# A change to a kernel

A Trainium2 kernel in raw Bass. Each change is traced through the code before it is run; then its result is given, and at the end why.

## The inputs

From the reference program:

~~~python
kernel_name = 'mk_gnn_resnorm_d4_gnn_r16_a645b5'
~~~

The reference program's inputs, by name, type and shape:

~~~text
x: float32 [3125, 64]
src: int32 [100000]
dst: int32 [100000]
edge_attr_4: float32 [100000, 4]
edge_type_9: int32 [100000]
node_vec: float32 [3125]
L0_gnn_Wq: float32 [64, 64]
L0_gnn_bq: float32 [64]
L0_gnn_Wk: float32 [64, 64]
L0_gnn_bk: float32 [64]
L0_gnn_Wv: float32 [64, 64]
L0_gnn_bv: float32 [64]
L0_gnn_Wo: float32 [64, 64]
L0_gnn_bo: float32 [64]
L0_gnn_Wf: float32 [64, 64]
L0_gnn_bf: float32 [64]
L0_gnn_gamma: float32 [64]
L0_gnn_beta: float32 [64]
L1_gnn_W: float32 [64, 64]
L1_gnn_We: float32 [3, 64]
L1_gnn_be: float32 [64]
L1_gnn_Wpre: float32 [192, 64]
L1_gnn_bpre: float32 [64]
L1_gnn_Wpost: float32 [832, 64]
L1_gnn_bpost: float32 [64]
L1_gnn_Wih: float32 [64, 192]
L1_gnn_bih: float32 [192]
L1_gnn_Whh: float32 [64, 192]
L1_gnn_bhh: float32 [192]
L2_gnn_W1a: float32 [64, 128]
L2_gnn_b1a: float32 [128]
L2_gnn_W1b: float32 [128, 128]
L2_gnn_b1b: float32 [128]
L2_gnn_W2a: float32 [128, 128]
L2_gnn_b2a: float32 [128]
L2_gnn_W2b: float32 [128, 128]
L2_gnn_b2b: float32 [128]
L2_gnn_Wlin: float32 [128, 64]
L2_gnn_blin: float32 [64]
L3_gnn_weights: float32 [3, 18, 64, 64]
L3_gnn_biases: float32 [3, 18, 64]
~~~

## The kernel

This version passes the check below. Parts that the changes do not touch are left out, as marked.

~~~python
from contextlib import ExitStack, nullcontext
import concourse.bass as bass
from concourse import mybir
F32 = mybir.dt.float32
BF16 = mybir.dt.bfloat16
I32 = mybir.dt.int32
I16 = mybir.dt.int16
U8 = mybir.dt.uint8
ALU = mybir.AluOpType
ACT = mybir.ActivationFunctionType
X_AXIS = mybir.AxisListType.X
P = 128
N, E, C, R = 3125, 100000, 64, 9
NB = 25
NP = NB * P
NV = N // NB
HEADS, HD = 4, 16
SLOTS = 16
REC = 6
EP, EW = 80, 1250
ROW = 125
NROW = E // ROW
NSTAGE = 2
STEPS = 6400
SP_ = STEPS // P
HI = 25
GW = 512
DIGITS = (0, 3, 8, 11, 16, 19, 22)
BINS = 64
BIG = 1.0e30
EPS = 1e-5
KV = 2 * C + 3
LREC = 8 * SLOTS
GBUF = SLOTS * KV
OWN = 3 * C + 3
GROUPS = [list(range(g, min(g + 4, NB))) for g in range(0, NB, 4)]
PAIRS = [list(range(g, min(g + 2, NB))) for g in range(0, NB, 2)]
def build(nc, a, out):
    dram = lambda name, shape, dt=F32: nc.dram_tensor(name, shape, dt, kind="Internal").ap()
# ... lines 40 to 55 left out
    with ExitStack() as ctx:
        sb = lambda name, shape, dt=F32: ctx.enter_context(nc.sbuf_tensor(name, shape, dt))
        sem = lambda name: ctx.enter_context(nc.semaphore(name))
        arena = sb("arena", [P, 26600])
        def at(off, parts, *shape, dt=F32):
            n = 1
            for s in shape:
                n *= s
            v = arena[0:parts, off:off + n]
            if dt != F32:
                v = v.bitcast(dt)
            if len(shape) == 2:
                v = v.rearrange("p (a b) -> p a b", b=shape[1])
            if len(shape) == 3:
                v = v.rearrange("p (a b c) -> p a b c", b=shape[1], c=shape[2])
            return v
# ... lines 72 to 87 left out
        G = [at(0, P, SLOTS, KV), at(GBUF, P, SLOTS, KV)]
# ... lines 89 to 227 left out
        tp = ctx.enter_context(nc.psum_tensor("tp", [P, 2, 512], F32))
        mm = ctx.enter_context(nc.psum_tensor("mm", [P, 2, 512], F32))
        l3 = ctx.enter_context(nc.psum_tensor("l3", [P, 3, 512], F32))
        hist = ctx.enter_context(nc.psum_tensor("hist", [P, 512], F32))
# ... lines 232 to 256 left out
        cnt_in = sem("cnt_in")
        l3_full, l3_used, final_done, final_out = (sem(n) for n in ("l3_full", "l3_used", "final_done", "final_out"))
        ones_back = sem("ones_back")
        l3_usedA, counts_ready, prod_summed = sem("l3_usedA"), sem("counts_ready"), sem("prod_summed")
# ... lines 261 to 288 left out
            def __init__(self, name, windows):
                if windows:
                    self.win_ready = sem(name + "_win_ready")
                    self.rec_landed = [sem(f"{name}_rec_landed{u}") for u in range(2)]
                    self.rec_used = sem(name + "_rec_used")
                self.rows_landed = [sem(f"{name}_rows_landed{u}") for u in range(2)]
                self.free = sem(name + "_free")
        LOOP0, LOOP1, LOOP2, LOOP3 = (Gather(f"loop{n}", n != 1) for n in range(4))
        def aligned(engine, begin, end):
            return nc.Fori(begin, end, engines=bass.OrderedEngineSet([engine.engine]),
                           head_slot={engine.engine: 0})
        block = ctx.enter_context(nc.Block())
        NCONST = 13
        NW = 42
        TP_H1 = 8 * len(GROUPS) + 1
        HALVES = [GROUPS[0:3], GROUPS[3:]]
        W1T = T2[0:C, 1100:1100 + C]
        MM_MLP = [2 + 2 * len(GROUPS) + 3 * len(PAIRS), 2 + 4 * len(GROUPS) + 3 * len(PAIRS)]
        NG = len(GROUPS)
        LAG = 8
        CHUNKS = [GROUPS[0:2], GROUPS[2:4], GROUPS[4:]]
        CHUNK_PAIRS = [PAIRS[0:4], PAIRS[4:8], PAIRS[8:]]
        MM_AGG = [MM_MLP[0] - 20 + k for k in (0, 2, 8)]
        MM_GRU = [MM_MLP[0] - 20 + k for k in (4, 11, 15)]
        FIRST = 3
# ... lines 314 to 324 left out
        WMAX = 64 * (NB - 1) + 32 + SLOTS
# ... lines 326 to 338 left out
        S = lambda k: small[:, k, :]
        SI = lambda k: smallI[:, k, :]
        def bc(ap2, n):
            return ap2.unsqueeze(2).to_broadcast([ap2.shape[0], ap2.shape[1], n])
        def bm(ap2, n):
            return ap2.unsqueeze(1).to_broadcast([ap2.shape[0], n, ap2.shape[1]])
# ... lines 345 to 404 left out
            def lin_rows(i, u):
                return lin_tab[u][bass.ds(i, 1)].rearrange("a p n -> (a p) n")
            def load_index(i, u):
                dma(lin[u][:, 0], lin_rows(i, u)[:, 0:SLOTS]).then_inc(index_in[u], 16)
            def load_attrs(i, u):
                dma(lin[u][:, 1:].rearrange("p k s -> p (k s)"), lin_rows(i, u)[:, SLOTS:]).then_inc(attrs_in[u], 16)
# ... lines 411 to 417 left out
            def load_step(i, u):
                sp.wait_ge(index_used, 2 * i + u + 1)
                load_index(i + 1, u)
                sp.wait_ge(hmin_ready, 2 * i + u + 2)
                load_attrs(i + 1, u)
# ... lines 423 to 444 left out
        def _(pool):
# ... lines 446 to 454 left out
            pool.memset(ones[:], 1.0).then_inc(consts, 1)
            pool.memset(triI[:], 0.0)
            pool.memset(triE[:], 0.0)
            pool.memset(triU[:], 0.0)
            pool.iota(binI[:], pattern=[[1, BINS + 1]], base=0, channel_multiplier=0).then_inc(consts, 1)
            pool.memset(zrow[:], 0.0).then_inc(consts, 1)
            pool.wait_ge(consts, 9)
            pool.drain()
            pool.affine_select(out=ident[:], in_=ident[:], compare_op=ALU.not_equal, fill=1.0, base=0,
                               pattern=[[-1, P]], channel_multiplier=1).then_inc(consts, 1)
            pool.affine_select(out=triI[:], in_=triI[:], compare_op=ALU.is_gt, fill=1.0, base=0,
                               pattern=[[-1, NB]], channel_multiplier=1).then_inc(consts, 1)
            pool.affine_select(out=triE[:], in_=triE[:], compare_op=ALU.is_ge, fill=1.0, base=0,
                               pattern=[[-1, NB]], channel_multiplier=1).then_inc(consts, 1)
            pool.affine_select(out=triU[:], in_=triU[:], compare_op=ALU.is_ge, fill=1.0, base=0,
                               pattern=[[-1, P]], channel_multiplier=1).then_inc(consts, 1)
            offs = bass.IndirectOffsetOnAxis
            def gather(dst, table, index):
                return pool.indirect_dma_start(dst, None, table, offs(ap=index, axis=0))
            def scatter(table, index, src, **kw):
                return pool.indirect_dma_start(table, offs(ap=index, axis=0), src, None, **kw)
            pool.wait_ge(unsorted_known, 1)
            flag = pool.value_load(unsorted[0:1, 0:1], min_val=0, max_val=1)
            with pool.If(flag > 0):
                pool.wait_ge(ptr_set, 16)
                for m, step in ((behind_m, -1), (before_m, 1)):
                    pool.affine_select(out=m, in_=m, compare_op=ALU.is_ge, fill=1.0, base=0,
                                       pattern=[[step, EP]], channel_multiplier=-step).then_inc(sort_masks, 1)
                ptr_rows = ptr_tab.rearrange("(n a) -> n a", a=1)
                with pool.Fori(0, EW) as i:
                    pool.wait_ge(column_ready, i + 1)
                    pool.sem_inc(pool_steps, 1)
                    gather(ptr_f[0:EP], ptr_rows, colD).then_inc(ptr_in, 16)
                    pool.wait_ge(pos_ready, i + 1)
                    pool.sem_inc(pool_steps, 1)
                    scatter(ptr_rows, ptr_i, next_f[0:EP], bounds_check=NP - 1, oob_is_err=False).then_inc(sort_out, 16)
                    scatter(sorted_dst, pos_i, colD).then_inc(sort_out, 16)
                    scatter(sorted_rec, pos_i, recC).then_inc(sort_out, 16)
            pool.wait_ge(dst_out, 16)
            dst_rows = dst_tab.rearrange("(t n) -> t n", n=ROW)
            for b in range(NB):
                pool.wait_ge(row_index, b // 5 + 1)
                gather(dstrow[:, b], dst_rows, SI(0)[:, b:b + 1]).then_inc(row_in[b // 5], 16)
            pool.iota(colI, pattern=[[1, GW]], base=0, channel_multiplier=0,
                      allow_small_or_imprecise_dtypes=True).then_inc(col_ready, 1)
            pool.wait_ge(w_spread, 1)
            pool.affine_select(out=Wslots[:], in_=Wslots[:], compare_op=ALU.is_ge, fill=0.0, base=0,
                               pattern=[[-3, SLOTS], [0, C]], channel_multiplier=1)
            pool.drain()
            pool.affine_select(out=Wslots[:], in_=Wslots[:], compare_op=ALU.is_ge, fill=0.0, base=2,
                               pattern=[[3, SLOTS], [0, C]], channel_multiplier=-1).then_inc(w_diag, 1)
            pool.wait_ge(plan_done, RANKS)
            for b in range(NB):
                scatter(own_tab, SI(3)[:, b:b + 1], ownN[:, b]).then_inc(info_out, 16)
            for k in range(NSTAGE):
                pool.wait_ge(stage_out[k], 16 * len(PAIRS[k::NSTAGE]))
            pool.wait_ge(rec_out, 32)
            def gather_loop(L, buf, table):
                pairs = pool.value_load(totI[0:1, 0:1], min_val=HI + 1, max_val=STEPS // 2 - 8)
                pool.wait_ge(L.win_ready, 1)
                gather(rec[0][:].rearrange("p s c -> p (s c)"), rec_tab, win[0][:]).then_inc(L.rec_landed[0], 16)
                with aligned(pool, 0, pairs) as i:
                    for u in range(2):
                        word = pool.value_load(stepW[0:1, bass.ds(2 * i + u, 1)], min_val=0, max_val=WMAX)
                        left = word & 31
                        pool.wait_ge(L.rec_landed[u], 16 * (i + 1))
                        pool.wait_ge(L.free, 2 * i + u + 1)
                        pool.sem_inc(pool_steps, 1)
                        for s in range(SLOTS):
                            if s == SLOTS // 2:
                                pool.wait_ge(L.win_ready, 2 * i + u + 2)
                                pool.wait_ge(L.rec_used, 2 * i + u + 1)
                                pool.sem_inc(pool_steps, 1)
                                gather(rec[1 - u][:].rearrange("p s c -> p (s c)"), rec_tab,
                                       win[1 - u][:]).then_inc(L.rec_landed[1 - u], 16)
                            with (pool.If(left >= s + 1) if s else nullcontext()):
                                gather(buf[u][:, s], table, rec[u][:, s, 0:1]).then_inc(L.rows_landed[u], 16)
                pool.wait_ge(L.rec_landed[0], 16 * (pairs + 1))
                pool.sem_inc(pool_steps, 1)
            pool.wait_ge(steps_in, 16)
            pool.wait_ge(codes_out, 16)
            gather_loop(LOOP0, G, kv_tab)
            pool.wait_ge(b_out, 16 * len(PAIRS))
            pairs = pool.value_load(totI[0:1, 0:1], min_val=HI + 1, max_val=STEPS // 2 - 8)
            with aligned(pool, 0, pairs) as i:
                for u in range(2):
                    word = pool.value_load(stepW[0:1, bass.ds(2 * i + u, 1)], min_val=0, max_val=WMAX)
                    left = word & 31
                    pool.wait_ge(index_in[u], 16 * (i + 1))
                    pool.wait_ge(LOOP1.free, 2 * i + u + 1)
                    pool.sem_inc(pool_steps, 1)
                    for s in range(SLOTS):
                        with (pool.If(left >= s + 1) if s else nullcontext()):
                            gather(G1[u][:, s], b_tab, row_of[u][:, s:s + 1]).then_inc(LOOP1.rows_landed[u], 16)
            pool.wait_ge(x_done, X2)
            big = pool.value_load(totI[0:1, 2:3], min_val=0, max_val=1)
            with pool.If(big > 0):
                for b in range(NB):
                    scatter(x2_tab, infoR[:, b, 0:1], xN[:, b]).then_inc(x2_out, 16)
                pool.wait_ge(x2_out, 16 * NB)
                gather_loop(LOOP2, G1, x2_tab)
                pool.wait_ge(tp_evac, TP_H1)
                for b in range(NB):
                    scatter(h1_tab, infoR[:, b, 0:1], h1R[:, b]).then_inc(h1_out, 16)
                pool.wait_ge(h1_out, 16 * NB)
                gather_loop(LOOP3, G3, h1_tab)
            pool.wait_ge(hist_out, 16)
            for b in range(NB):
                gather(cntR[:, b, 0], cnt_tab, infoR[:, b, 0:1]).then_inc(cnt_in, 16)
            for b in range(NB):
                pool.wait_ge(final_done, b // 4 + 1)
                scatter(out, infoR[:, b, 0:1], sumL3[:, b], bounds_check=N - 1, oob_is_err=False).then_inc(
                    final_out, 16)
            pool.wait_ge(final_out, 16 * NB)
        @block.tensor
        def _(pe):
            ring = {"tp": 0, "mm": 0}
            def transpose_group(aps):
                k = ring["tp"]
                if k >= 2:
                    pe.wait_ge(tp_evac, k - 1)
                for j, ap in enumerate(aps):
                    last = pe.transpose(tp[0:ap.shape[1], k % 2, j * P:(j + 1) * P], ap, ident[:])
                last.then_inc(tp_full, 1)
                ring["tp"] = k + 1
            def transpose_all(src, w=None):
                for g in GROUPS:
                    transpose_group([src(b) for b in g])
                pe.wait_ge(tp_evac, ring["tp"])
            def product_group(parts):
                k = ring["mm"]
                if k >= 2:
                    pe.wait_ge(mm_evac, k - 1)
                for rows, cols, terms in parts:
                    for t, (l, r) in enumerate(terms):
                        last = pe.matmul(mm[0:rows, k % 2, cols[0]:cols[1]], l, r,
                                         start=(t == 0), stop=(t == len(terms) - 1))
                last.then_inc(mm_full, 1)
                ring["mm"] = k + 1
            cols = lambda b: slice(b * P, (b + 1) * P)
            pe.wait_ge(consts, NCONST)
            pe.wait_ge(descents_found, 1)
            pe.matmul(l3[:, 2, 0:2], ones[0:EP, :], descents, start=True, stop=True).then_inc(descents_summed, 1)
            pe.wait_ge(unsorted_known, 1)
            flag = pe.value_load(unsorted[0:1, 0:1], min_val=0, max_val=1)
            with pe.If(flag > 0):
                with pe.Fori(0, EW) as i:
                    pe.wait_ge(column_ready, i + 1)
                    pe.matmul(l3[:, 2, 0:P], colF.to_broadcast([P, P]), ident[:], start=True, stop=True).then_inc(
                        column_spread, 1)
            pe.wait_ge(consts, NCONST)
            pe.wait_ge(pads_clear, 1)
            pe.wait_ge(x_in, 32)
            transpose_all(lambda b: xN[:, b])
            pe.wait_ge(w_in, 16 * NW)
            for pair in PAIRS:
                product_group([(P, (4 * C * j, 4 * C * (j + 1)), [(T1[0:C + 1, cols(b)], Wkvqf[:])])
                               for j, b in enumerate(pair)])
            k = ring["tp"]
            pe.wait_ge(tp_evac, k - 1)
            pe.transpose(tp[0:C, k % 2, 0:C], W1[:], ident[0:C, 0:C]).then_inc(tp_full, 1)
            ring["tp"] = k + 1
            pe.wait_ge(edge_full, 1)
            pe.wait_ge(we_spread, 1)
            product_group([(P, (C * j, C * (j + 1)), [(WeB[:, j], Wedge[:])]) for j in range(4)]
                          + [(P, (4 * C, 4 * C + 1), [(ones[0:NV, :], lsum[0:NV, 0:1])]),
                             (3 * SLOTS, (5 * C, 6 * C), [(WeR[:].rearrange("p s k -> p (s k)"), Wedge[:])])])
            pe.wait_ge(tp_evac, ring["tp"])
            product_group([(C, (0, 3 * C), [(W1T, Wabm[0:C])])])
            pe.wait_ge(plan_done, STARTS)
            pe.matmul(l3[0:P - 1, 1, 0:1], ident[:, 1:P], S(START_)[:, 0:1], start=True, stop=True).then_inc(
                plan_sums, 1)
            pe.wait_ge(plan_done, BINNED)
            pe.matmul(l3[:, 2, 0:BINS], triU[:], own_bin[:], start=True, stop=False)
            pe.matmul(l3[:, 2, 0:BINS], ones[:], reach[:, 1:], start=False, stop=True).then_inc(plan_sums, 1)
            pe.wait_ge(plan_done, MAXIMA)
            pe.transpose(l3[0:NB, 0, 0:P], S(BLKMAX_), ident[:]).then_inc(plan_sums, 1)
            pe.wait_ge(plan_done, ROUNDS)
            pe.matmul(l3[:, 1, 0:NB], bcast[:, 0], triI[:], start=True, stop=True)
            pe.matmul(l3[:, 1, NB:2 * NB], bcast[:, 0], triE[:], start=True, stop=True)
            pe.matmul(l3[:, 1, 2 * NB:3 * NB], bcast[:, 1], ident[0:NB, 0:NB], start=True, stop=True).then_inc(
                plan_sums, 1)
            def clear_counts():
                pe.matmul(l3[:, 0, :], zerosb[:, 0:P], zerosb[:], start=True, stop=True)
            def count_slots(hot):
                for j in range(4):
                    last = pe.matmul(l3[:, 0, :], identB[:], hot[:, j], start=False, stop=True, skip_group_check=True)
                return last
            def transpose_counts(done):
                pe.wait_ge(at_ready, done)
                pe.wait_ge(a_copied, done)
                for c in range(GW // P):
                    last = pe.transpose(tp[:, 0, c * P:(c + 1) * P], packed[:, c * P:(c + 1) * P], ident[:])
                last.then_inc(at_full, 1)
            pe.wait_ge(tp_evac, ring["tp"])
            pe.wait_ge(mm_evac, ring["mm"])
            pe.wait_ge(steps_in, 16)
            pe.wait_ge(oh_ready, 1)
            pe.wait_ge(hist_oh, 1)
            pe.matmul(hist[:, 0:NB * R], zerosb[:, 0:P], zerosb[:, 0:NB * R], start=True, stop=True)
            clear_counts()
            def count_types(n, g, u):
                pe.wait_ge(hist_oh, g + 2)
                for j in range(8):
                    last = pe.matmul(hist[:, 0:NB * R], oh_lo[:, u, :, j], oh_hi[n][u][:, :, j],
                                     start=False, stop=True, skip_group_check=True)
                last.then_inc(hist_mm, 1)
            pe.drain().then_inc(at_full, 1)
            pairs = pe.value_load(totI[0:1, 0:1], min_val=HI + 1, max_val=STEPS // 2 - 8)
            def step0(i, u, with_hist):
                if True:
                    word = pe.value_load(stepW[0:1, bass.ds(2 * i + u, 1)], min_val=0, max_val=WMAX)
                    new = word & 32
                    pe.wait_ge(ohA_ready, 2 * i + u + 1)
                    count_slots(onehotA).then_inc(ohA_summed, 1)
                    with pe.If(new > 0):
                        pe.wait_ge(a_copied, finished(word))
                        clear_counts()
                    for q in range(3):
                        pe.wait_ge(oh_ready, 6 * i + 3 * u + q + 2)
                        count_slots(onehot[:, (u + q) % 2]).then_inc(oh_summed, 1)
# ... lines 676 to 728 left out
            def transpose_sums(c):
                pe.wait_ge(sums_done, AGG + c)
                for h in range(2):
                    for g in CHUNKS[c]:
                        transpose_group([agg[:, b, 2 * h:2 * h + 2].rearrange("p a c -> p (a c)") for b in g])
            def mix_sums(c):
                pe.wait_ge(tp_evac, ring["tp"])
                pe.wait_ge(mm_evac, ring["mm"])
                lo = CHUNKS[c][0][0]
                for g in CHUNKS[c]:
                    product_group([(P, (P * j, P * (j + 1)),
                                    [(aggT[h][:, cols(b - lo)], Wagg[:, h].rearrange("p a c -> p (a c)"))
                                     for h in range(2)])
                                   for j, b in enumerate(g)])
            def transpose_out(c):
                pe.wait_ge(sums_done, OUT + c)
                for g in CHUNKS[c]:
                    transpose_group([sR[:, b] for b in g])
# ... lines 747 to 770 left out
            def conv_begin(c, b):
                n = NB * c + b
                depth = len(conv_banks[c])
                pe.wait_ge(at_in[n % 5], 16 * (n // 5 + 1))
                if n >= 4:
                    pe.wait_ge(conv_evac, NB * c + b - depth + 1)
            def conv_terms(c, b, lo, hi):
                parts = parts3 if c else parts2
                w = parts.shape[2] * parts.shape[3]
                n = NB * c + b
                for t in range(lo, hi):
                    last = pe.matmul(conv_banks[c][b % len(conv_banks[c])][:, 0:w], atL[n % 5][:, cols(t)],
                                     parts[:, t].rearrange("p k c -> p (k c)"), start=(t == 0), stop=(t == NB - 1))
                if hi == NB:
                    last.then_inc(conv_full, 1)
            span = lambda g: slice(g[0] * P, (g[-1] + 1) * P)
            zT, hTs = {}, {}
            def first_z(gi):
                pe.wait_ge(z_done, gi + 1)
                transpose_group([sR[:, b] for b in GROUPS[gi]])
                zT[gi] = ring["tp"]
            def first_a(gi):
                pe.wait_ge(tp_evac, zT[gi])
                product_group([(P, (0, P * len(GROUPS[gi])), [(W1a[:], T1[0:C, span(GROUPS[gi])])])])
            def first_b(gi):
                pe.wait_ge(mm_evac, MM_MLP[0] + 2 * gi + 1)
                n = len(GROUPS[gi])
                product_group([(P, (0, P * n), [(W1b[:], ring2(0, gi, n))])])
            def first_h(gi):
                pe.wait_ge(mm_evac, MM_MLP[0] + 2 * gi + 2)
                transpose_group([hT[:, cols(b)] for b in GROUPS[gi]])
            def second_z(gi):
                pe.wait_ge(z_done, NG + gi + 1)
                pe.wait_ge(tp_evac, ring["tp"])
                for j, b in enumerate(GROUPS[gi]):
                    last = pe.transpose(tp[:, 0, j * P:(j + 1) * P], h1R[:, b], ident[:])
                last.then_inc(tp_full, 1)
                ring["tp"] += 1
                zT[gi] = ring["tp"]
            def second_a(gi):
                pe.wait_ge(tp_evac, zT[gi])
                n = len(GROUPS[gi])
                product_group([(P, (0, P * n), [(W2a[:], ring2(0, gi, n))])])
            def second_b(gi):
                if gi:
                    pe.wait_ge(x_done, X2 + gi)
                pe.wait_ge(mm_evac, MM_MLP[1] + 3 * gi + 1)
                n = len(GROUPS[gi])
                product_group([(P, (0, P * n), [(W2b[:], ring2(1, gi, n))])])
            def second_lin(gi):
                pe.wait_ge(mm_evac, MM_MLP[1] + 3 * gi + 2)
                n = len(GROUPS[gi])
                h2 = ring2(2, gi, n)
                product_group([(P, (C * j, C * (j + 1)), [(h2[:, cols(j)], Wlin[:]), (ones[0:1, :], rowsB[0:1, 3])])
                               for j in range(n)])
            def third_x(gi):
                pe.wait_ge(x_done, X2 + gi + 1)
                pe.wait_ge(tp_evac, ring["tp"])
                for j, b in enumerate(GROUPS[gi]):
                    last = pe.transpose(tp[0:C, 0, j * P:(j + 1) * P], x1R[:, b], ident[:])
                last.then_inc(tp_full, 1)
                ring["tp"] += 1
                hTs[gi] = ring["tp"]
            def relations(b):
                if b % 4 == 0:
                    pe.wait_ge(tp_evac, hTs[b // 4])
                for j in (2, 0, 1):
                    if b and j == 2:
                        pe.wait_ge(l3_usedA, b)
                    if b and j < 2:
                        pe.wait_ge(l3_used, 2 * b - 1 + j)
                    pe.matmul(rel_banks[j][:, 0:6 * C], T1[0:C + 1, cols(b)],
                              Wrel[:, 6 * j:6 * j + 6].rearrange("k r n -> k (r n)"), start=True, stop=True).then_inc(
                        l3_full, 1)
            def layers(conv):
# ... lines 846 to 853 left out
                for b in range(NB):
                    if conv and b >= FIRST:
                        conv_begin(0, b)
                        conv_terms(0, b, 0, NB)
                    for gi, g in enumerate(GROUPS):
# ... lines 859 to 864 left out
                        if b == g[-1] + 4:
                            first_h(gi)
                head = lambda lo, hi: conv_terms(1, 0, lo, hi) if conv else None
                first_a(NG - 2)
                if conv:
# ... lines 870 to 891 left out
                for s in range(NB):
                    tail = conv and s > 0
                    if tail:
                        if s == 1:
# ... lines 896 to 937 left out
        def _(act):
            row = lambda v: v.rearrange("(a n) -> a n", a=1)
            ring = {"tp": 0, "mm": 0, "q": 0}
            def copy_transposed(dst, n, width):
                k = ring["tp"]
                act.wait_ge(tp_full, k + 1)
                act.activation(dst, tp[0:width, k % 2, 0:n], ACT.Copy).then_inc(tp_evac, 1)
                ring["tp"] = k + 1
            def copy_all(dst, width):
                for g in GROUPS:
                    copy_transposed(dst[0:width, g[0] * P:(g[-1] + 1) * P], P * len(g), width)
            def asked():
                act.wait_ge(act_q, ring["q"] + 1)
                ring["q"] += 1
            n = 0
            def w(dst, src):
                nonlocal n
                act.dma_start(dst, src).then_inc(w_in, 16)
                n += 1
# ... lines 957 to 993 left out
            def copy_counts(done):
                act.wait_ge(at_full, done)
                act.activation(packed, l3[:, 0, :], ACT.Copy).then_inc(a_copied, 1)
            def copy_tiles(done):
                act.wait_ge(at_out, 16 * done)
                act.wait_ge(at_full, done + 1)
                act.activation(atS, tp[:, 0, :], ACT.Copy).then_inc(at_ready, 1)
# ... lines 1001 to 1034 left out
            copy_all(T1, C)
            def std(lo=0, hi=NB):
                asked()
                act.activation(S(STD_)[:, lo:hi], S(VAR_)[:, lo:hi], ACT.Sqrt, bias=epsb[:], scale=1.0 / C).then_inc(
                    act_r, 1)
            def take_pair(k):
                pair = PAIRS[k]
                bank = 2 + len(PAIRS) + len(GROUPS) + k
                s = slice(pair[0], pair[-1] + 1)
                v = mm[:, bank % 2].rearrange("p (b c) -> p b c", c=4 * C)[:, 0:len(pair)]
                act.wait_ge(mm_full, bank + 1)
                act.activation(sR[:, s], v[:, :, C:2 * C], ACT.Copy).then_inc(ab_done, 1)
                act.activation(aR[:, s], v[:, :, 0:C], ACT.Copy)
                act.activation(mpR[:, s], v[:, :, 2 * C:3 * C], ACT.Copy).then_inc(mm_evac, 1)
            def copy_half(half):
                for g in half:
                    copy_transposed(T2[0:C, g[0] * P:(g[-1] + 1) * P], P * len(g), C)
            first, second = ((half[0][0], half[-1][-1] + 1) for half in HALVES)
            std(*first)
            std(*first)
            copy_half(HALVES[0])
            for k in range(4):
                take_pair(k)
            std(*second)
            for k in range(4, 6):
                take_pair(k)
            std(*second)
            copy_half(HALVES[1])
            for k in range(6, len(PAIRS)):
                take_pair(k)
            pairs = act.value_load(totI[0:1, 0:1], min_val=HI + 1, max_val=STEPS // 2 - 8)
            def unpack(i):
                act.wait_ge(pack_split, i + 2)
                act.wait_ge(at_stored, 16 * (i + 1))
                sums = lambda k: edge_sums[:, k, bass.ds(i, 1)]
                act.activation(a_un3[:, 0], digits_of(even_sb)[:, 0:3], ACT.Copy, accum_out=sums(0))
                act.activation(a_un3[:, 1], digits_of(odd_sb)[:, 0:3], ACT.Copy, accum_out=sums(1))
                act.activation(a_un[:, 6 * GW:], digits_of(top_sb)[:, 0], ACT.Copy, accum_out=sums(2))
                act.drain().then_inc(pack_cast, 1)
                act.dma_start(at_tab[bass.ds(i, 1)].rearrange("a p n -> (a p) n"), a_un).then_inc(at_stored, 16)
# ... lines 1075 to 1090 left out
                    step1(i, u, u == 0)
            with act.Fori(HI, pairs) as i:
                for u in range(2):
                    step1(i, u, False)
            act.wait_ge(at_stored, 16 * (NB + 1))
            def chunk_std(c):
                lo, hi = CHUNKS[c][0][0], CHUNKS[c][-1][-1] + 1
                asked()
                act.activation(agg[:, lo:hi, 3], accS2[:, lo:hi], ACT.Sqrt, bias=epsb[:]).then_inc(act_r, 1)
            def copy_sums(c):
                lo = CHUNKS[c][0][0]
                for h in range(2):
                    for g in CHUNKS[c]:
                        copy_transposed(aggT[h][:, (g[0] - lo) * P:(g[-1] + 1 - lo) * P], P * len(g), P)
            def copy_out(c):
                for g in CHUNKS[c]:
                    copy_transposed(T1[0:C, g[0] * P:(g[-1] + 1) * P], P * len(g), C)
            def take_gates(c, first, last):
                lo = CHUNKS[c][0][0]
                for k in range(first, last):
                    pair = CHUNK_PAIRS[c][k]
                    bank = MM_GRU[c] + k
                    b = slice(pair[0] - lo, pair[-1] + 1 - lo)
                    v = mm[:, bank % 2].rearrange("p (b c) -> p b c", c=4 * C)[:, 0:len(pair)]
                    act.wait_ge(mm_full, bank + 1)
                    act.activation(gates[c][:, b, 0:2 * C], v[:, :, 0:2 * C], ACT.Sigmoid)
                    act.activation(gates[c][:, b, 2 * C:], v[:, :, 2 * C:], ACT.Copy).then_inc(mm_evac, 1)
            def chunk_tanh(c):
                s = slice(CHUNKS[c][0][0], CHUNKS[c][-1][-1] + 1)
                asked()
                act.activation(sR[:, s], sR[:, s], ACT.Tanh).then_inc(act_r, 1)
            chunk_std(0)
            copy_sums(0)
            chunk_std(1)
            copy_sums(1)
            chunk_std(2)
            copy_out(0)
            act.wait_ge(sums_done, AGG + 2)
            take_gates(0, 0, 4)
            chunk_tanh(0)
            copy_sums(2)
            copy_out(1)
            take_gates(1, 0, 2)
            std(0, 8)
            take_gates(1, 2, 4)
            copy_out(2)
            chunk_tanh(1)
            take_gates(2, 0, 2)
            std(8, 16)
            take_gates(2, 2, 5)
            chunk_tanh(2)
            std(16, 25)
            def relu(gi, k, dst, n, bias):
                act.wait_ge(mm_full, k + 1)
                act.activation(dst, mm[:, k % 2, 0:n], ACT.Relu, bias=bcol[:, bias:bias + 1]).then_inc(mm_evac, 1)
            def first_z(gi):
                g = GROUPS[gi]
                copy_transposed(T1[0:C, g[0] * P:(g[-1] + 1) * P], P * len(g), C)
            def first_a(gi):
                n = len(GROUPS[gi])
                relu(gi, MM_MLP[0] + 2 * gi, ring2(0, gi, n), P * n, 0)
            def first_b(gi):
                g = GROUPS[gi]
                relu(gi, MM_MLP[0] + 2 * gi + 1, hT[:, g[0] * P:(g[-1] + 1) * P], P * len(g), 1)
            def first_h(gi):
                g = GROUPS[gi]
                copy_transposed(h1R[:, g[0]:g[-1] + 1].rearrange("p b c -> p (b c)"), P * len(g), P)
            for gi in range(NG - 2):
                first_z(gi)
                first_a(gi)
                first_b(gi)
                first_h(gi)
            first_z(NG - 2)
            first_a(NG - 2)
            first_z(NG - 1)
            first_b(NG - 2)
            first_a(NG - 1)
            first_h(NG - 2)
            first_b(NG - 1)
            first_h(NG - 1)
            def copy_single(dst, n, width):
                act.wait_ge(tp_full, ring["tp"] + 1)
                act.activation(dst, tp[0:width, 0, 0:n], ACT.Copy).then_inc(tp_evac, 1)
                ring["tp"] += 1
            act.wait_ge(counts_ready, 1)
            def scale_terms(b):
                act.wait_ge(l3_full, 3 * b + 1)
                if b >= 2:
                    act.wait_ge(prod_summed, b - 1)
                for k in range(6):
                    r = 12 + k
                    last = act.activation(prodL3[b % 2][:, r * C:(r + 1) * C], rel_banks[2][:, k * C:(k + 1) * C],
                                          ACT.Copy, scale=cntR[:, b].rearrange("p a r -> p (a r)")[:, r:r + 1])
                last.then_inc(l3_usedA, 1)
            for s in range(NB):
                for gi, g in enumerate(GROUPS):
                    if s == g[-1] + 3:
                        std(g[0], g[-1] + 1)
                for gi, g in enumerate(GROUPS):
                    n = len(g)
                    if s == g[-1] + 2:
                        relu(gi, MM_MLP[1] + 3 * gi + 1, ring2(2, gi, n), P * n, 3)
                    if s == g[-1] + 1:
                        copy_single(ring2(0, gi, n), P * n, P)
                        relu(gi, MM_MLP[1] + 3 * gi, ring2(1, gi, n), P * n, 2)
                    if s == g[-1] + 4:
                        copy_single(T1[0:C, g[0] * P:(g[-1] + 1) * P], P * n, C)
                b = s - LAG
                if b >= 0:
                    scale_terms(b)
                    if b - 1 in [g[-1] for g in GROUPS]:
                        std((b - 1) // 4 * 4, b)
            copy_single(ring2(0, NG - 1, 1), P, P)
            relu(NG - 2, MM_MLP[1] + 3 * NG - 5, ring2(2, NG - 2, 4), 4 * P, 3)
            scale_terms(17)
            relu(NG - 1, MM_MLP[1] + 3 * NG - 4, ring2(1, NG - 1, 1), P, 2)
            scale_terms(18)
            std(20, 24)
            scale_terms(19)
            copy_single(T1[0:C, 20 * P:24 * P], 4 * P, C)
            relu(NG - 1, MM_MLP[1] + 3 * NG - 2, ring2(2, NG - 1, 1), P, 3)
            scale_terms(20)
            std(24, 25)
            std(16, 20)
            scale_terms(21)
            copy_single(T1[0:C, 24 * P:25 * P], P, C)
            for b in range(22, NB):
                scale_terms(b)
            std(20, 24)
            std(24, 25)
        @block.vector
        def _(dve):
            ring = {"mm": 0, "q": 0, "stage": 0}
            tt, ts, stt, red_ = dve.tensor_tensor, dve.tensor_scalar, dve.scalar_tensor_tensor, dve.tensor_reduce
            d = dve.drain
            def mm_take(fn):
                k = ring["mm"]
                dve.wait_ge(mm_full, k + 1)
                fn(mm[:, k % 2]).then_inc(mm_evac, 1)
                ring["mm"] = k + 1
            def ask(ins):
                ins.then_inc(act_q, 1)
                ring["q"] += 1
                dve.wait_ge(act_r, ring["q"])
            dve.memset(xN[96:P], 0.0)
            dve.memset(nv[96:P], 0.0)
            dve.memset(T1[C:C + 1], 1.0)
            dve.memset(Wabm[C:C + 1, 0:2 * C], 0.0)
            dve.memset(zerosb[:], 0.0)
            dve.memset(codes[:], 1.0)
            dve.memset(totF[:, 1:2], float(E))
            dve.memset(epsb[:], EPS)
            dve.memset(accT[:], 0.0)
            d().then_inc(pads_clear, 1)
            dve.wait_ge(consts, NCONST)
            dve.tensor_copy(nodeF[:], nodeI[:])
            dve.tensor_copy(slotF[:], slotI[:])
            dve.tensor_copy(gF[:], gI[:])
            ts(relF[:], relI[:], 1.0, None, op0=ALU.add)
            dve.tensor_copy(identB[:], ident[:])
            dve.tensor_copy(binF[:], binI[:])
            dve.wait_ge(edges_in, 96)
            descending = at(18750, EP, EW - 1)
            tt(descending, dst_sb[:, 1:], dst_sb[:, 0:EW - 1], ALU.is_lt)
            tt(descents[:, 1:2], dst_next, dst_sb[:, EW - 1:], ALU.is_lt)
            d()
            red_(descents[:, 0:1], descending, X_AXIS, ALU.add)
            d().then_inc(descents_found, 1)
            def build_records():
                dve.tensor_copy(rec_sb[:, :, 0], src_sb)
                dve.tensor_copy(rec_sb[:, :, 5], typ_sb)
                dve.tensor_copy(rec_sb[:, :, 1:5], attr_sb.bitcast(I32))
                d()
            dve.wait_ge(descents_summed, 1)
            red_(totF[:, 0:1], l3[:, 2, 0:2], X_AXIS, ALU.add)
            d()
            ts(unsorted[:], totF[:, 0:1], 1.0, None, op0=ALU.min)
            d().then_inc(unsorted_known, 1)
            flag = dve.value_load(unsorted[0:1, 0:1], min_val=0, max_val=1)
            with dve.If(flag > 0):
                build_records()
                dve.memset(S(START_), 0.0)
                dve.memset(before_m, 0.0)
                dve.memset(behind_m, 0.0)
                dve.memset(colF, 0.0)
                d().then_inc(chunk_used, 2)
                with dve.Fori(0, EP // 2) as i:
                    for u in range(2):
                        dve.wait_ge(chunk_in[u], 16 * (i + 1))
                        for b in range(NB):
                            ts(junk_sort, chunk[u], nodeF[:, b:b + 1], None, op0=ALU.is_lt, op1=ALU.add,
                               accum_out=S(K_)[:, b:b + 1])
                            d()
                        tt(S(START_), S(START_), S(K_), ALU.add)
                        d().then_inc(chunk_used, 1)
                d().then_inc(counts_done, 1)
                dve.wait_ge(sort_masks, 2)
                def load_column(i):
                    dve.tensor_copy(colD, dst_sb[:, bass.ds(i, 1)])
                    dve.tensor_copy(colF[0:EP], dst_sb[:, bass.ds(i, 1)])
                    dve.tensor_copy(recC.unsqueeze(1), rec_sb[:, bass.ds(i, 1), :])
                    d().then_inc(column_ready, 1)
                def place_column(i):
                    dve.wait_ge(column_spread, i + 1)
                    ts(same, l3[0:EP, 2, 0:EP], colF[0:EP], None, op0=ALU.is_equal)
                    d()
                    tt(same2, same, before_m, ALU.mult)
                    d()
                    tt(same, same, behind_m, ALU.mult)
                    d()
                    red_(rank_f[0:EP], same2, X_AXIS, ALU.add)
                    red_(behind_f[0:EP], same, X_AXIS, ALU.add)
                    d()
                    dve.wait_ge(ptr_in, 16 * (i + 1))
                    tt(pos_f[0:EP], ptr_f[0:EP], rank_f[0:EP], ALU.add)
                    ts(ptr_to[0:EP], behind_f[0:EP], float(NP), None, op0=ALU.mult)
                    d()
                    tt(ptr_i, ptr_to[0:EP], colF[0:EP], ALU.add)
                    ts(next_f[0:EP], pos_f[0:EP], 1.0, None, op0=ALU.add)
                    dve.tensor_copy(pos_i, pos_f[0:EP])
                    d().then_inc(pos_ready, 1)
                load_column(0)
                with dve.Fori(0, EW - 1) as i:
                    place_column(i)
                    dve.wait_ge(sort_out, 48 * (i + 1))
                    load_column(i + 1)
                place_column(EW - 1)
                dve.wait_ge(resorted, 32)
                d()
            d().then_inc(dst_final, 1)
            dve.tensor_copy(tmin_small, dst_sb[:, 0:EW:ROW]).then_inc(tmin_cast, 1)
            with dve.If(flag < 1):
                build_records()
            d().then_inc(rec_built, 1)
            dve.wait_ge(tmin_in, 16)
            d()
            for g in range(0, NB, 5):
                for b in range(g, g + 5):
                    ts(junk16[:, b % 5 // 3, NROW * (b % 5 % 3):NROW * (b % 5 % 3 + 1)], tminB, nodeF[:, b:b + 1], None,
                       op0=ALU.is_lt, op1=ALU.add, accum_out=S(K_)[:, b:b + 1])
# ... lines 1331 to 1341 left out
            def count_rows(g):
                dve.wait_ge(row_in[g // 5], 16 * 5)
                tt(cmp_row[:, g:g + 5], dstrow[:, g:g + 5], bc(nodeF[:, g:g + 5], ROW), ALU.is_lt)
                d()
                red_(S(CNT_)[:, g:g + 5], cmp_row[:, g:g + 5], X_AXIS, ALU.add)
# ... lines 1347 to 1525 left out
            def load_word(reg, g):
                w = dve.value_load(stepW[0:1, bass.ds(g, 1)], min_val=0, max_val=WMAX)
                dve.reg_mov(reg, dve.snap(w))
            def expect_rows(u):
                left = dve.snap(word[u]) & 31
                dve.reg_add(landed[u], landed[u], dve.snap(left * 16))
            def wait_rows(L, u):
                dve.wait_ge(L.rows_landed[u], dve.snap(landed[u]))
            def prepare_step(g, u):
                load_word(ahead[u], g + 2)
                expect_rows(u)
            def end_step(u):
                dve.reg_mov(before, word[u])
                dve.reg_mov(word[u], ahead[u])
            def begin_loop(L, windows=True):
                dve.reg_mov(before, 0)
                for u in range(2):
                    dve.reg_mov(landed[u], 0)
                    load_word(word[u], u)
                    if windows:
                        next_window(L, u, block_in(word[u]))
                prepare_step(0, 0)
                if windows:
                    d().then_inc(L.rec_used, 1)
                d().then_inc(L.free, 2)
            def next_window(L, u, blk):
                p_ = small[:, PTR_, bass.ds(blk, 1)]
                ts(win[u][:], p_, float(E), None, op0=ALU.min)
                d()
                tt(p_, p_, small[:, PER_, bass.ds(blk, 1)], ALU.add)
                d().then_inc(L.win_ready, 1)
            def step_head(L, i, u):
                blk = block_in(word[u])
                dve.wait_ge(L.rec_landed[u], 16 * (i + 1))
                next_window(L, u, block_in(ahead[u]))
                r_ = small[:, REM_, bass.ds(blk, 1)]
                stt(out=masks[u], in0=slotF[:], scalar=r_, in1=slotOK[:, bass.ds(blk, 1), :].rearrange("p a s -> p (a s)"),
                    op0=ALU.is_lt, op1=ALU.mult)
                d()
                tt(r_, r_, small[:, PER_, bass.ds(blk, 1)], ALU.subtract)
                return blk
            def reset_loop():
                dve.tensor_copy(S(PTR_), infoR[:, :, 1])
                dve.tensor_copy(S(REM_), S(DEGR_))
# ... lines 1570 to 1585 left out
            def type_hots(n, g, t, u):
                dve.wait_ge(hist_mm, g + 1)
                cols = bass.ds(t, 8)
                tt(oh_lo[:, u], lane_of[n], bm(partB[:, cols], P), ALU.is_equal)
                tt(oh_hi[n][u], code_of[n], bm(codeB[:, cols], NB * R), ALU.is_equal).then_inc(hist_oh, 1)
# ... lines 1591 to 1648 left out
            def layernorm(dst, src, lo=0, hi=NB, tmp=scr):
                dst, src, tmp = dst[:, lo:hi], src[:, lo:hi], tmp[:, 0:hi - lo]
                mu, var, std = (S(k)[:, lo:hi] for k in (MU_, VAR_, STD_))
                red_(mu, src, X_AXIS, ALU.add)
                d()
# ... lines 1654 to 1660 left out
                ask(d())
                dve.reciprocal(std, std)
                d()
                tt(dst, dst, bc(std, C), ALU.mult)
                d()
            zp = small[:, ZP_:ZP_ + 4, :].rearrange("p a b -> p (a b)").rearrange("p (b h) -> p b h", h=HEADS)
# ... lines 1667 to 1728 left out
            def step1(i, u, with_hist):
# ... lines 1730 to 1745 left out
                if with_hist:
                    type_hots(1, 2 * i + u + 2 * HI, 8 * (2 * i + u) + 16 * HI, u)
                if with_hist and u == 0:
                    dve.wait_ge(pack_in, 16 * (i + 1))
                    dve.wait_ge(pack_cast, i + 1)
# ... lines 1751 to 1771 left out
            def range_of(c):
                lo, hi = CHUNKS[c][0][0], CHUNKS[c][-1][-1] + 1
                return slice(lo, hi), hi - lo
# ... lines 1775 to 1801 left out
            def candidate_of(c):
                s, n = range_of(c)
                gate = lambda k: gates[c][:, 0:n, k * C:(k + 1) * C]
                dve.wait_ge(mm_evac, MM_GRU[c] + len(CHUNK_PAIRS[c]))
                tt(sR[:, s], gate(0), gate(3), ALU.mult)
                d()
                tt(sR[:, s], sR[:, s], gate(2), ALU.add)
                ask(d())
# ... lines 1810 to 1821 left out
            def split(parts, src, rest):
                dve.tensor_copy(parts[:, :, 0], src)
                d()
                tt(rest, src, parts[:, :, 0], ALU.subtract)
                d()
                dve.tensor_copy(parts[:, :, 1], rest)
                d()
                tt(rest, rest, parts[:, :, 1], ALU.subtract)
                d()
                dve.tensor_copy(parts[:, :, 2], rest)
                d().then_inc(parts_ready, 1)
# ... lines 1833 to 1861 left out
                        prepare_step(2 * i + u + 1, 1 - u)
                        d()
                        red_(red[:, 0:w], prod[:, :, 0:w].rearrange("p s c -> p c s"), X_AXIS, ALU.add)
                        d()
                        v_ = acc[:, bass.ds(blk, 1), :]
                        tt(v_, v_, red[:, 0:w].unsqueeze(1), ALU.add)
                        end_step(u)
                        d().then_inc(L.free, 1)
                dve.wait_ge(L.rec_landed[0], 16 * (pairs + 1))
                reset_loop()
            def conv_sum(c, b, acc, w):
                dve.wait_ge(conv_full, NB * c + b + 1)
                red_(acc[:, b], conv_banks[c][b % len(conv_banks[c])][:, 0:3 * w].rearrange("p (k c) -> p c k", k=3),
                     X_AXIS, ALU.add).then_inc(conv_evac, 1)
            def split_h1(gi):
                g = GROUPS[gi]
                s = slice(g[0], g[-1] + 1)
                dve.wait_ge(tp_evac, TP_H1 - 2 * NG + (2 * gi + 2 if gi < NG - 2 else NG + gi + 1))
                split(parts3[:, s], h1R[:, s], rest3[:, 0:len(g)])
            def count_all():
                dve.wait_ge(cnt_in, 16 * NB)
                dve.tensor_copy(cntR[:, :, 1], accT[:])
                d()
                red_(S(CNTT_), cnts, X_AXIS, ALU.add)
                d()
                ts(S(CNTT_), S(CNTT_), 1.0, None, op0=ALU.max)
                d()
                dve.reciprocal(S(CNTT_), S(CNTT_))
                d()
                tt(cnts, cnts, bc(S(CNTT_), 2 * R), ALU.mult)
                d().then_inc(counts_ready, 1)
            def third_x(gi):
                g = GROUPS[gi]
                s, n, k = slice(g[0], g[-1] + 1), len(g), MM_MLP[1] + 3 * gi + 2 + (gi == NG - 2)
                if gi == NG - 2:
                    dve.wait_ge(mm_evac, k)
                dve.wait_ge(mm_full, k + 1)
                tt(sR[:, s], xN[:, s], mm[:, k % 2, 0:C * n].rearrange("p (b c) -> p b c", c=C), ALU.add).then_inc(
                    mm_evac, 1)
                d()
                layernorm(x1R, sR, g[0], g[-1] + 1, scr3)
                d().then_inc(x_done, 1)
            def relation_terms(b):
                if b >= 2:
                    dve.wait_ge(prod_summed, b - 1)
                for j in range(2):
                    dve.wait_ge(l3_full, 3 * b + 2 + j)
                    tt(prodL3[b % 2][:, 6 * C * j:6 * C * (j + 1)].rearrange("p (r c) -> p r c", c=C),
                       rel_banks[j][:, 0:6 * C].rearrange("p (r c) -> p r c", c=C),
                       bc(cnts[:, b, 6 * j:6 * j + 6], C), ALU.mult).then_inc(l3_used, 1)
            def relation_sum(b):
                d()
                dve.wait_ge(l3_usedA, b + 1)
                red_(sumL3[:, b], prodL3[b % 2].rearrange("p (r c) -> p c r", c=C), X_AXIS, ALU.add).then_inc(
                    prod_summed, 1)
            def finish(lo, hi):
                d()
                tt(sumL3[:, lo:hi], sumL3[:, lo:hi], x1R[:, lo:hi], ALU.add)
                d()
                layernorm(sumL3, sumL3, lo, hi, scr3)
                d().then_inc(final_done, 1)
            def layers(conv):
                if not conv:
                    sum_loop(LOOP2, G1, acc2, C)
                for b in range(NB):
                    if conv:
                        conv_sum(0, b, acc2, C)
                    for gi, g in enumerate(GROUPS):
                        if b == g[-1]:
                            d()
                            s = slice(g[0], b + 1)
                            tt(sR[:, s], xN[:, s], acc2[:, s], ALU.add)
                            d().then_inc(z_done, 1)
                        if conv and b == g[-1] + 5:
                            split_h1(gi)
                if conv:
                    for gi in range(NG - 2, NG):
                        split_h1(gi)
                else:
                    dve.wait_ge(tp_evac, TP_H1)
                    sum_loop(LOOP3, G3, acc3, 2 * C)
                count_all()
                for s in range(NB):
                    if conv:
                        conv_sum(1, s, acc3, 2 * C)
                    for gi, g in enumerate(GROUPS):
                        if s == g[-1]:
                            d()
                            w = slice(g[0], s + 1)
                            tt(h1R[:, w], h1R[:, w], acc3[:, w], ALU.add)
                            d().then_inc(z_done, 1)
                        if s == g[-1] + 3:
                            third_x(gi)
                    b = s - LAG
                    if b >= 0:
                        relation_terms(b)
                    if b >= 1:
                        relation_sum(b - 1)
                        if b - 1 in [g[-1] for g in GROUPS]:
                            finish((b - 1) // 4 * 4, b)
                for b in range(NB - LAG, NB):
                    if b == 18:
                        third_x(NG - 2)
                    relation_terms(b)
                    if b == 20:
                        third_x(NG - 1)
                    relation_sum(b - 1)
                    if b == 20:
                        finish(16, 20)
                    if b == 24:
                        finish(20, 24)
                relation_sum(NB - 1)
                finish(NB - 1, NB)
            cnts = cntR.rearrange("p b a r -> p b (a r)")
            big = dve.value_load(totI[0:1, 2:3], min_val=0, max_val=1)
            at_x2 = dict(ring)
            with dve.If(big < 1):
                layers(True)
            ring.update(at_x2)
            with dve.If(big > 0):
                layers(False)
INPUTS = ["x", "src", "dst", "edge_attr_4", "edge_type_9", "node_vec",
          *("L0_gnn_" + k for k in ("Wq", "bq", "Wk", "bk", "Wv", "bv", "Wo", "bo", "Wf", "bf", "gamma", "beta")),
          *("L1_gnn_" + k for k in ("W", "We", "be", "Wpre", "bpre", "Wpost", "bpost", "Wih", "bih", "Whh", "bhh")),
          *("L2_gnn_" + k for k in ("W1a", "b1a", "W1b", "b1b", "W2a", "b2a", "W2b", "b2b", "Wlin", "blin")),
          "L3_gnn_weights", "L3_gnn_biases"]
def kernel(**inputs):
    import numpy as np
    import concourse.bacc as bacc
    from concourse import mybir as mb
    from concourse.bass_utils import run_bass_kernel_spmd
    nc = bacc.Bacc("TRN2", target_bir_lowering=False, num_devices=1)
    arrays, args = {}, {}
    for name in INPUTS:
        v = np.ascontiguousarray(inputs[name])
        arrays["in_" + name] = v
        args[name] = nc.dram_tensor("in_" + name, v.shape, mb.dt.from_np(v.dtype), kind="ExternalInput").ap()
    out = nc.dram_tensor("out_0", (N, C), mb.dt.float32, kind="ExternalOutput").ap()
    build(nc, args, out)
    r = run_bass_kernel_spmd(nc, [arrays], core_ids=[0])
    return r.results[0]["out_0"]
~~~

## The check

Each version is built for the chip and then run in the instruction-level simulator with its race detector on. The run must end, and the outputs must be finite and agree with the reference within bounds. A version can fail by a data race, a semaphore race, a deadlock, NaN or inf, wrong values, a read of memory that it has not written, or a refusal by the build. The simulator fills memory that was never written with NaN and refuses most reads of bytes that still belong to an earlier tile.

## Change 1, to the kernel above

~~~diff
--- before.py
+++ after.py
@@ -1198,12 +1198,13 @@
                 b = s - LAG
                 if b >= 0:
                     scale_terms(b)
-                    if b - 1 in [g[-1] for g in GROUPS]:
+                    if b - 1 in [g[-1] for g in GROUPS] and s < NB - 1:
                         std((b - 1) // 4 * 4, b)
             copy_single(ring2(0, NG - 1, 1), P, P)
             relu(NG - 2, MM_MLP[1] + 3 * NG - 5, ring2(2, NG - 2, 4), 4 * P, 3)
             scale_terms(17)
             relu(NG - 1, MM_MLP[1] + 3 * NG - 4, ring2(1, NG - 1, 1), P, 2)
+            std(12, 16)
             scale_terms(18)
             std(20, 24)
             scale_terms(19)
@@ -1211,13 +1212,13 @@
             relu(NG - 1, MM_MLP[1] + 3 * NG - 2, ring2(2, NG - 1, 1), P, 3)
             scale_terms(20)
             std(24, 25)
-            std(16, 20)
             scale_terms(21)
             copy_single(T1[0:C, 24 * P:25 * P], P, C)
+            std(16, 20)
             for b in range(22, NB):
                 scale_terms(b)
-            std(20, 24)
-            std(24, 25)
+            std(20, 23)
+            std(23, 25)
         @block.vector
         def _(dve):
             ring = {"mm": 0, "q": 0, "stage": 0}
@@ -1969,9 +1970,9 @@
                     if b == 20:
                         finish(16, 20)
                     if b == 24:
-                        finish(20, 24)
+                        finish(20, 23)
                 relation_sum(NB - 1)
-                finish(NB - 1, NB)
+                finish(23, NB)
             cnts = cntR.rearrange("p b a r -> p b (a r)")
             big = dve.value_load(totI[0:1, 2:3], min_val=0, max_val=1)
             at_x2 = dict(ring)
~~~

### Trace

1. The diff, hunk by hunk.
 - ACT loop: `std((b - 1) // 4 * 4, b)` is skipped at s = 24 (range 12:16).
 - ACT tail: `std(12, 16)` goes after the second relu, before `scale_terms(18)`.
 - ACT tail: `std(16, 20)` goes after `scale_terms(21)` and the T1 copy of block 24.
 - ACT end: ranges become 20:23 and 23:25. Semaphores: act_q, act_r; bytes: S(VAR_), S(STD_).
 - DVE: `finish(20, 23)` at b = 24, then `finish(23, NB)`. Touches sumL3, x1R, scr3, final_done.

2. Do the request ranges still pair up? DVE asks from s = 6: third_x(0), third_x(1), 0:4, third_x(2), 4:8, third_x(3), 8:12, third_x(4) at s = 22, 12:16 at s = 24, 20:24 at b = 18, 24:25 then 16:20 at b = 20, 20:23, 23:25. ACT issues the same until s = 22, then 12:16, 20:24, 24:25, 16:20, 20:23, 23:25. The lists agree entry by entry, so every Sqrt works on the range requested.

3. Can delayed `std(12, 16)` lock DVE? DVE sits in finish(12,16) with relation_terms(16) and relation_sum(15) done: l3_used = 34, prod_summed = 16. `scale_terms(17)` wants prod_summed >= 16, met, and l3_full >= 52. relations(17) j = 2 wants l3_usedA >= 17, given by scale_terms(16) at s = 24; relations(16) wants l3_used 31 and 32, met. Its T1 block was copied at s = 23.

4. The two relus and copy_single before it: second_z(6) wants z_done NG + 7, signalled at s = 24 before finish. second_b(5) wants x_done X2 + 5, given by third_x(4) at s = 22. second_a(6) is mm index +17 and wants evacuation through +15, the relu of second_a(5) in the loop at s = 24. The PE's issue order in this tail is left out, so only printed waits are tested; none of these asks for a DVE result after finish(12,16). `scale_terms(18)` would want prod_summed >= 17, and stands after the std.

5. Can delayed `std(16, 20)` lock? At b = 20 DVE has done relation_terms(20), third_x(6), relation_sum(19): l3_used = 42, prod_summed = 20, x_done = X2 + 7. `scale_terms(21)` wants prod_summed >= 20 and relations(21) j = 2, behind l3_usedA >= 21 and relations(20)'s l3_used 39 and 40. The T1 copy needs the PE's third_x(6), which wants X2 + 7. Printed waits are met; the PE order there is unseen.

6. Are the new finish ranges legal? x1R 20:24 and 24:25 were made by third_x(5) and third_x(6). relation_sum(22) precedes the first call and relation_sum(24) the second. Widths 3 and 2 are below the 4 already used of scr3. STD slices belong to their own requests.

7. Who consumes final_done? Pool runs `pool.wait_ge(final_done, b // 4 + 1)` and then scatters `sumL3[:, b]` to out.
 - Increments: 0:4 gives 1, 4:8 gives 2, 8:12 gives 3, 12:16 gives 4, 16:20 gives 5, 20:23 gives 6, 23:25 gives 7.
 - b = 0 waits 1, covered. b = 12 waits 4, covered. b = 20, 21, 22 wait 6, covered by finish(20,23).
 - b = 23 waits 23 // 4 + 1 = 6. Block 23 is finished only with increment 7.
 - b = 24 waits 7, covered.

8. Does anything else hold the b = 23 scatter? Between the b = 22 and b = 23 scatters there is only that wait; `final_out` is awaited after the loop. After increment 6 DVE still runs relation_sum(24), then `tt(sumL3[:, lo:hi], sumL3[:, lo:hi], x1R[:, lo:hi], ALU.add)` with lo = 23, and a layernorm into the same slice. These writes to sumL3[:, 23] have no edge to the DMA read. The Trainium skill says engines are independent processors synchronised only through semaphores, and unsynchronised access to the same memory is a real hazard. The suspicion holds.

9. Weighing: request pairing and printed waits support reaching the tail. The unordered read of sumL3[:, 23] against DVE's writes exists on every schedule; stale values in out would be its consequence, with the race met first. A hang through unseen PE order stays a lesser possibility. The forecast is a data race on sumL3 block 23.

Verdict before the run: it fails with a data race (chance of passing: 4 in 100).

### Result

The version failed with a data race.

~~~text
RaceCondition: Single-core race (core 0)
WRITE(arena) without proper synchronization with prior op READ(arena) that updates final_out to 384, but this WRITE only waited on final_out >= 0. The prior op is SDMA packets on SWDGE queue 0 (qPoolDynamic) engines 0,1,2,3,4,5,6,7,8,9,10,11,12,13,14,15 (#1791 on engine 0).
Prior Instruction I-2224 :  PL DMACopy out=[dt.float32@out_0_set:[[64, 3125], [1, 64]]] in=[dt.float32@arena_set+25172:[[26600, 128], [1, 64]], dt.int32@infoR_set+69:[[75, 128], [1, 1]], R[Pool_val_3124_2222]] queue=qPoolDynamic mode=Copy oob_is_err=False cce_op=AluOpType.bypass single_packet=False ant_dge_precooked=False  update:S[final_out]+=16
Current Instruction I-9472 : DVE TensorTensor out=[dt.float32@arena_set+25172:[[26600, 128], [1, 128]]] in=[dt.float32@arena_set+25172:[[26600, 128], [1, 128]], dt.float32@x1R_set+1472:[[1600, 128], [1, 128]]] op=AluOpType.add 
~~~

## Trying a fix

Steps 7 and 8 found this fault. The message's 384 on `final_out` is 24 scatters of 16, so I-2224 is block 23's DMA; it reads arena column 25172, where DVE's I-9472, the 128-wide add of `finish(23, NB)`, writes. That scatter must wait for increment 7.

~~~diff
--- before.py
+++ after.py
@@ -563,5 +563,5 @@
                 gather(cntR[:, b, 0], cnt_tab, infoR[:, b, 0:1]).then_inc(cnt_in, 16)
             for b in range(NB):
-                pool.wait_ge(final_done, b // 4 + 1)
+                pool.wait_ge(final_done, b // 4 + 1 + (b == 23))
                 scatter(out, infoR[:, b, 0:1], sumL3[:, b], bounds_check=N - 1, oob_is_err=False).then_inc(
                     final_out, 16)
~~~

Block 23 now waits for 7, the increment of `finish(23, NB)`, as block 24 does; all other waits keep their values. DVE gives exactly seven increments and waits on no final scatter, so the higher count closes no cycle. The first run already reached the first add of `finish(23, NB)`, past most of the tail whose PE order is unseen. What remains is the last request, matched by `std(23, 25)`, and a fault hidden behind the race, which seems unlikely. Chance of passing: 96 in 100.

The patched version passed the check.

The run confirms the raised wait and shows that the tail ends without a deadlock in the simulator; the patched version was not run on a chip. The patch cures the fault: 7 is the lowest count that covers block 23, and no other block's wait moves. It gives up the overlap of that block's scatter with `finish(23, NB)`. The regrouped ranges and moved `std` calls passed together, none tested alone.

## Why change 1 failed

A scatter may start only once `final_done` has reached the count that the finish of its own block raises. Before the change, `b // 4 + 1` gave that count for every block, because each finish covered one group of four and block 24 stood alone.

By the code a chip would be harmed too: nothing orders block 23's scatter after that block's last add and layernorm, so unfinished values can reach `out` (not run).

The trace in hindsight. The forecast was right, and by the right cause: steps 7 and 8 decided it, and the first conflicting write that step 8 named is the instruction reported. The request order in step 2 and the `prod_summed` counts in steps 3 to 5 agree with the printed lines. Steps 4 and 5 left the PE's tail order open because those lines are left out; the patched version, which differs only in the Pool wait, passed, and that settles the doubt about a hang for the simulator.

To carry over. When a change regroups the blocks that a producer signals per increment, recompute every consumer's wait formula for each block whose finishing increment changes its number, here `b // 4 + 1` at b = 23.
